# Re-staging of the layer-1 bias split through a DRAM scratch, and a new division of the early weight-chunk splits among ScalarE, GpSimd and VectorE

A Trainium2 kernel in raw Bass, reviewed for correctness before it was run.

## The reference

~~~python
import numpy as np
import jax
import jax.numpy as jnp
def _softmax(x, axis=-1):
    return jax.nn.softmax(x, axis=axis)
def _gelu(x):
    return jax.nn.gelu(x, approximate=True)
def _silu(x):
    return jax.nn.silu(x)
def _sigmoid(x):
    return jax.nn.sigmoid(x)
def _layernorm(x, axis=-1, eps=1e-05):
    m = jnp.mean(x, axis=axis, keepdims=True)
    v = jnp.var(x, axis=axis, keepdims=True)
    return (x - m) / jnp.sqrt(v + eps)
def _scatter_add(tgt, idx, src, axis=0):
    return tgt.at[idx].add(src)
def _segment_sum(src, seg, n):
    return jax.ops.segment_sum(src, seg, n)
kernel_name = 'mk_adaln_ffn_d1_seqx_r4_291817'
def setup_inputs(seed: int=0):
    np.random.seed(seed)
    _w = jnp.asarray
    def _rec_inputs():
        import jax
        import jax.numpy as jnp
        _rk = jax.random.key(seed)
        x = 7.22e-05 + 1 * jax.random.normal(jax.random.fold_in(_rk, 1), (2, 1024, 256), jnp.float32)
        _lenS = 1024 - jax.random.randint(jax.random.fold_in(_rk, 7), (2,), 0, max(1, 1024 // 4) + 1, jnp.int32)
        _lenS2 = 1024 - jax.random.randint(jax.random.fold_in(_rk, 8), (2,), 0, max(1, 1024 // 4) + 1, jnp.int32)
        cond_8 = jax.random.uniform(jax.random.fold_in(_rk, 11), (2, 8), jnp.float32, 0.0, 0.999837)
        return (x, cond_8)
    x, cond_8 = _rec_inputs()
    def _L0_cond_setup():
        import jax, jax.numpy as jnp
        import numpy as np
        key = jax.random.key(seed)
        k1, k2, k3, k4, k5 = jax.random.split(key, 5)
        B, N, T, O, G = (32, 64, 256, 256, 8)
        x = jax.random.normal(k1, (B, N, T), dtype=jnp.float32)
        y = jax.random.uniform(k2, (B, G), dtype=jnp.float32)
        weight = jax.random.normal(k3, (G, O, T), dtype=jnp.float32) * (1.0 / np.sqrt(T))
        mask = jax.random.uniform(k4, (O, T), dtype=jnp.float32)
        bias = jax.random.normal(k5, (O,), dtype=jnp.float32)
        return {'x': x, 'y': y, 'weight': weight, 'mask': mask, 'bias': bias}
    _L0_cond_all = _L0_cond_setup()
    _L0_cond_in = {k: v for k, v in _L0_cond_all.items() if k in ('weight', 'mask', 'bias')}
    del _L0_cond_all
    def _L0_ffn_setup():
        import jax, jax.numpy as jnp
        import numpy as np
        B, S, D, H, E = (4, 512, 256, 1024, 8)
        key = jax.random.key(seed)
        ks = jax.random.split(key, 8)
        s_d = 1.0 / np.sqrt(D)
        s_h = 1.0 / np.sqrt(H)
        return {'x': jax.random.normal(ks[0], (B, S, D), dtype=jnp.float32), 'gate_w': jax.random.uniform(ks[1], (E, D), jnp.float32, -s_d, s_d), 'gate_b': jax.random.uniform(ks[2], (E,), jnp.float32, -s_d, s_d), 'w1': jax.random.uniform(ks[3], (E, H, D), jnp.float32, -s_d, s_d), 'b1': jax.random.uniform(ks[4], (E, H), jnp.float32, -s_d, s_d), 'w2': jax.random.uniform(ks[5], (E, D, H), jnp.float32, -s_h, s_h), 'b2': jax.random.uniform(ks[6], (E, D), jnp.float32, -s_h, s_h)}
    _L0_ffn_all = _L0_ffn_setup()
    _L0_ffn_in = {k: v for k, v in _L0_ffn_all.items() if k in ('gate_w', 'gate_b', 'w1', 'b1', 'w2', 'b2')}
    del _L0_ffn_all
    return {'x': x, 'cond_8': cond_8, 'L0_cond_weight': _L0_cond_in['weight'], 'L0_cond_mask': _L0_cond_in['mask'], 'L0_cond_bias': _L0_cond_in['bias'], 'L0_ffn_gate_w': _L0_ffn_in['gate_w'], 'L0_ffn_gate_b': _L0_ffn_in['gate_b'], 'L0_ffn_w1': _L0_ffn_in['w1'], 'L0_ffn_b1': _L0_ffn_in['b1'], 'L0_ffn_w2': _L0_ffn_in['w2'], 'L0_ffn_b2': _L0_ffn_in['b2']}
def reference(x, cond_8, L0_cond_weight, L0_cond_mask, L0_cond_bias, L0_ffn_gate_w, L0_ffn_gate_b, L0_ffn_w1, L0_ffn_b1, L0_ffn_w2, L0_ffn_b2):
    import jax
    import jax.numpy as jnp
    def _L0_cond_ref(x, y, weight, mask, bias):
        import jax, jax.numpy as jnp
        import numpy as np
        masked_w = weight * mask[None, :, :]
        w_bot = jnp.einsum('bg,got->bot', y, masked_w)
        return jnp.einsum('bnt,bot->bno', x, w_bot) + bias
    def _L0_ffn_ref(x, gate_w, gate_b, w1, b1, w2, b2):
        import jax, jax.numpy as jnp
        import numpy as np
        B, S, D, H, E = (4, 512, 256, 1024, 8)
        b, s, d = x.shape
        xf = x.reshape(-1, d)
        logits = xf @ gate_w.T + gate_b
        top1 = jnp.argmax(logits, axis=-1)
        out = jnp.zeros_like(xf)
        n_experts = w1.shape[0]
        for e in range(n_experts):
            h = jax.nn.relu(xf @ w1[e].T + b1[e])
            y = h @ w2[e].T + b2[e]
            out = out + jnp.where((top1 == e)[:, None], y, jnp.zeros((), y.dtype))
        return out.reshape(b, s, d)
    x = x + _L0_ffn_ref(_L0_cond_ref(x, cond_8, L0_cond_weight, L0_cond_mask, L0_cond_bias), L0_ffn_gate_w, L0_ffn_gate_b, L0_ffn_w1, L0_ffn_b1, L0_ffn_w2, L0_ffn_b2)
    return x
_drawn_inputs = setup_inputs
def setup_inputs(seed=0):
    import zlib
    import numpy as np
    out = dict(_drawn_inputs(seed))
    spreads = {}
    factors = {'L0_ffn_b1': 4.216, 'L0_ffn_b2': 3.278}
    for name, (base, spread) in spreads.items():
        noise = np.random.default_rng([zlib.crc32(name.encode()), seed]).standard_normal(out[name].shape)
        drawn = base * np.exp(spread * noise) if base else spread * noise
        out[name] = jnp.asarray(drawn.astype(out[name].dtype))
    for name, factor in factors.items():
        out[name] = (out[name] * factor).astype(out[name].dtype)
    return out
~~~

## The kernel before

This version passed the check below.

Parts that the change does not touch are left out, as marked.

~~~python
from contextlib import ExitStack
import concourse.bass as bass
from concourse import mybir
ALU = mybir.AluOpType
ACT = mybir.ActivationFunctionType
AX = mybir.AxisListType
F32 = mybir.dt.float32
F16 = mybir.dt.float16
BF16 = mybir.dt.bfloat16
I32 = mybir.dt.int32
P = 128
B, S, D = 2, 1024, 256
E, H, G = 8, 1024, 8
TOK = B * S
TT = TOK // P
TPB = S // P
KD = D // P
KH = H // P
SLOT_TILES = TOK // P + E - 1
ST = SLOT_TILES + 1
NT = SLOT_TILES + 3
CW = KD * D
CH = 1024
CPL = D * H // P // CH
CPE = 2 * CPL
CHUNKS = E * CPE
AHEAD = 2
POOL_SPLITS = 6
LOADED = 3 * CPE
EARLY = 8
PER_PAIR, PER_FIRST = 3, 2
WSCALE = 64.0
RING = 4
HALF = KH * P // 2
SURE = TOK // P
LOOPS = (SURE - 2) // RING
AFTER = 2 + LOOPS * RING
STORES = ((0, 6), (6, 11), (11, 14), (14, 16))
B1_ROWS = 36
X16_PLACE = LOADED + AHEAD
B1_PLACE = X16_PLACE + 4
XC = 512
def build(nc, x_t, x_rows, cond_y, cond_w, cond_mask, cond_bias, gate_t, gate_b, w_all, b1_t, b2, out):
    xf_rows = nc.dram_tensor("xf_rows", [TOK, D], F32, kind="Internal").ap()
    with ExitStack() as ctx:
        def sb(name, shape, dt=F32):
            return ctx.enter_context(nc.sbuf_tensor(name, shape, dt))
        def sem(name):
            return ctx.enter_context(nc.semaphore(name))
        wsp = sb("wsp", [P, (CHUNKS + AHEAD) * 2 * CH], F16)
        def place32(n):
            return wsp[:, bass.ds(n * 2 * CH, 2 * CH)].bitcast(F32)
        def hi_of(n):
            return wsp[:, bass.ds(n * 2 * CH, CH)]
        def lo_of(n):
            return wsp[:, bass.ds(n * 2 * CH + CH, CH)]
        at = (CHUNKS + AHEAD - 2 * CPE) * 2 * CH
        condw = wsp[:, at:at + CPE * 2 * CH].bitcast(F32).rearrange("p (g n) -> p g n", g=G)
        at += CPE * 2 * CH
        xT = wsp[:, at:at + CPE * 2 * CH].bitcast(F32).rearrange("p (k n) -> p k n", k=KD)
        x16 = wsp[:, X16_PLACE * 2 * CH:(X16_PLACE + 4) * 2 * CH].rearrange("p (a k n) -> p a k n", a=2, k=KD)
        stage = sb("stage", [P, TT * D + 5 * CW])
        xf = stage[:, 0:TT * D].rearrange("p (t n) -> p t n", n=D)
# ... lines 64 to 69 left out
        mask = stage[:, at:at + CW]
        w1s = stage[:, 0:2 * CPL * CH].bitcast(F16).rearrange("p (b n) -> p b n", b=2)
        w2s = stage[:, 2 * CPL * CH:3 * CPL * CH].bitcast(F16).rearrange("p (b n) -> p b n", b=2)
        hT = sb("hT", [P, 2, 2, KH * P], F16)
        products = hT[:, :, :, :].rearrange("p b a n -> p (b a n)").bitcast(F32).rearrange("p (r n) -> p r n", n=CW)
        logits_t = hT[0:E, :, :, :].rearrange("p b a n -> p (b a n)").bitcast(F32)
        b2_all = sb("b2_all", [P, E, D])
        y_all = sb("y_all", [P, B * G])
        gate = sb("gate", [P, KD, E])
        bias_col = sb("bias_col", [P, KD])
        gate_w = sb("gate_w", [P, B, KD * E])
        logit_bias = sb("logit_bias", [E, 1])
        gate_bias = sb("gate_bias", [E, 1])
        b1_parts = sb("b1_parts", [B1_ROWS, E, 2, P], F16)
        chunk_of = sb("chunk_of", [B1_ROWS, 4, P], F16)
        b1_raw = place32(B1_PLACE)[0:B1_ROWS, :], place32(B1_PLACE + 1)[0:B1_ROWS, :]
        ident = sb("ident", [P, P])
        ones = sb("ones", [P, E * TT])
        before = sb("before", [P, P], BF16)
        ones_h = sb("ones_h", [P, P], BF16)
        iota_r = sb("iota_r", [P, P], BF16)
        e_less_8 = sb("e_less_8", [P, E])
        tile_no = sb("tile_no", [P, ST])
        tile_at = sb("tile_at", [P, NT])
        usual_goal = sb("usual_goal", [P, NT])
        tok_tile = sb("tok_tile", [P, TT])
        part_no = sb("part_no", [P, 1])
        best = sb("best", [P, TT])
# ... lines 98 to 128 left out
        psum = ctx.enter_context(nc.psum_tensor("psum", [P, 8, 512], F32))
# ... lines 130 to 176 left out
        experts_known = sem("experts_known")
        routed = sem("routed")
        x_in = [sem(f"x_in{n}") for n in range(RING)]
        res_in = [sem(f"res_in{n}") for n in range(RING)]
        stored = [sem(f"stored{n}") for n in range(RING)]
        res_ready = sem("res_ready")
        xT_ps = sem("xT_ps")
        xhi_ready = sem("xhi_ready")
        xlo_ready = sem("xlo_ready")
        w1_ready = sem("w1_ready")
        w2_ready = sem("w2_ready")
        h_ps = sem("h_ps")
        b1_scaled = sem("b1_scaled")
        hhi_ready = sem("hhi_ready")
        hlo_ready = sem("hlo_ready")
        y_ps = sem("y_ps")
        y_ready = sem("y_ready")
        N_CONST = 12
        RANKS_AFTER = 2
        HIGH_AFTER = (0, 1, 5, 9, 12)
        def b1_flat(row, n):
            return b1_parts[row:row + 4, n * E // 2:(n + 1) * E // 2, :, :].rearrange("p e q m -> p (e q m)")
        def late(i, n):
            return not isinstance(i, int) or i >= n
        class Plan:
            def __init__(self, eng, i):
                word = eng.value_load(tile_plan[0:1, bass.ds(i + 1, 1)], min_val=0, max_val=(1 << 18) - 1)
                self.expert, self.next_expert = word & 7, (word >> 3) & 7
                self.goal, self.next_goal = (word >> 6) & 31, (word >> 11) & 31
                self.same, self.next_same = (word >> 16) & 1, (word >> 17) & 1
        def following_plan(eng, i, plan):
            return None if isinstance(i, int) and i == SLOT_TILES - 1 else Plan(eng, i + 1)
        def split_chunks(eng, split, done, goal):
            more = goal - done
            with eng.If(more > 0):
                with eng.Fori(0, more) as m:
                    split(nc.s_assert_within(done + m, 0, CHUNKS - EARLY - 1, skip_runtime_bounds_check_because=
                                             "done + m < goal, which is at most CHUNKS - EARLY"))
            with eng.Else():
                eng.nop()
# ... lines 217 to 234 left out
            for i in range(AFTER, SLOT_TILES):
                plan = tile(i, i % 2, i % RING, i // RING + 1, plan)
        block = ctx.enter_context(nc.Block())
        @block.sync
        def _(sp):
            sp.dma_start(y_all[:, :], cond_y.partition_broadcast(P)).then_inc(ld_y, 16)
            for n in range(4):
                sp.dma_start(condw[:, 2 * n:2 * n + 2, :], cond_w[n]).then_inc(ld_cw[n], 16)
                if n == 0:
                    sp.dma_start(mask, cond_mask).then_inc(ld_mask, 16)
            for b in range(B):
                sp.dma_start(xT[:, :, b * S:(b + 1) * S], x_t[:, :, b * S:(b + 1) * S]).then_inc(ld_x[b], 16)
            for row in (0, 32):
                for n in range(2):
                    sp.dma_start(b1_raw[n][row:row + 4, :], b1_t[n]).then_inc(ld_b1, 16)
            def load_chunk(e, q):
                src = w_all[bass.ds(e, 1), :, q * CH:(q + 1) * CH].rearrange("o p n -> (o p) n")
                sp.dma_start(place32(e * CPE + q + AHEAD), src).then_inc(ld_chunk[q], 16)
            def confirm(q, turn):
                sp.wait_ge(ld_chunk[q], 16 * turn)
                sp.sem_inc(landed, 1)
            def store_rows(n):
                t, end = STORES[n]
                sp.wait_ge(rows_ready, end)
                sp.dma_start(xf_rows[t * P:end * P, :].rearrange("(t p) d -> p t d", p=P),
                             xf[:, t:end, :]).then_inc(rows_stored[n], 16)
            for q in range(CPE):
                load_chunk(0, q)
            for e in range(1, LOADED // CPE):
                for q in range(CPE):
                    confirm(q, e)
                    load_chunk(e, q)
            sp.dma_start(b2_all[:, :, :], b2.partition_broadcast(P)).then_inc(ld_b2, 16)
            for q in range(CPE):
                confirm(q, LOADED // CPE)
            for n in range(len(STORES)):
                store_rows(n)
            sp.wait_ge(x_in[1], 16)
            sp.wait_ge(wbot0_ready, 1)
            sp.wait_ge(wbot1_ready, 1)
            sp.wait_ge(rows_ps, TT)
            sp.wait_ge(b1_ready, 1)
            for n in range(len(STORES)):
                sp.wait_ge(rows_stored[n], 16)
            load_chunk(LOADED // CPE, 0)
            load_chunk(LOADED // CPE, 1)
            with sp.Fori(LOADED // CPE, E - 1) as e:
                for q in range(CPE):
                    confirm(q, e + 1)
                    load_chunk(e + (q + 2) // CPE, (q + 2) % CPE)
            for q in range(CPE):
                confirm(q, E)
                if q + 2 < CPE:
                    load_chunk(E - 1, q + 2)
        @block.gpsimd
        def _(pool):
            g = nc.gpsimd
            g.memset(ident[:, :], 0.0).then_inc(pool_step, 1)
            g.memset(ones_h[:, :], 1.0).then_inc(pool_step, 1)
            pool.wait_ge(pool_step, 2)
            g.affine_select(out=ident[:, :], in_=ident[:, :], compare_op=ALU.not_equal, fill=1.0, base=0,
                            pattern=[[-1, P]], channel_multiplier=1).then_inc(consts, 1)
            g.memset(ones[:, :], 1.0).then_inc(consts, 1)
            g.memset(b1_parts[:, :, :, :], 0.0).then_inc(consts, 1)
            g.memset(chunk_of[:, :, :], 0.0).then_inc(pool_step, 1)
            for n, row in enumerate((0, 32)):
                pool.wait_ge(pool_step, n + 3)
                g.affine_select(out=chunk_of[row:row + 4, :, :], in_=chunk_of[row:row + 4, :, :],
                                compare_op=ALU.not_equal, fill=1.0, base=0, pattern=[[-1, 4], [0, P]],
                                channel_multiplier=1).then_inc(pool_step, 1)
            pool.wait_ge(pool_step, 5)
            acc = wbot[:, 1, :, :].rearrange("p k n -> p (k n)")
            for n in range(1, 4):
                pool.wait_ge(product_ready, n + 1)
                g.tensor_tensor(acc, products[:, 0, :] if n == 1 else acc, products[:, n, :], ALU.add).then_inc(cond_sum, 1)
                pool.wait_ge(cond_sum, n)
            g.affine_select(out=before[:, :], in_=ones_h[:, :], compare_op=ALU.is_gt, fill=0.0, base=0,
                            pattern=[[1, P]], channel_multiplier=-1).then_inc(consts, 1)
            def iota(t, pattern, base=0, cm=0):
                g.iota(t, pattern, base=base, channel_multiplier=cm,
                       allow_small_or_imprecise_dtypes=True).then_inc(consts, 1)
            iota(iota_r[:, :], [[1, P]])
            iota(e_less_8[:, :], [[1, E]], base=-E)
            iota(tile_no[:, :], [[1, ST]])
            iota(tile_at[:, :], [[P, NT]], base=-P)
            iota(tok_tile[:, :], [[1, TT]], base=-TT)
            iota(part_no[:, :], [[0, 1]], cm=1)
            iota(usual_goal[:, :], [[PER_PAIR, NT // 2], [PER_FIRST, 2]], base=-PER_FIRST)
            pool.wait_ge(x16_hi_ready, 1)
            g.tensor_tensor(x16[:, 1, :, 0:S], xT[:, :, 0:S], x16[:, 0, :, 0:S], ALU.subtract).then_inc(x16_lo_ready[0], 1)
            g.memset(same[:, :], 0.0).then_inc(consts, 1)
            g.memset(xg[:, :, :], 0.0).then_inc(pool_step, 1)
            g.memset(res[:, :, :], 0.0).then_inc(pool_step, 1)
            for n in range(POOL_SPLITS):
                pool.wait_ge(hi_ready, n + 1)
                raw = place32(n + AHEAD)
                g.tensor_scalar(raw, raw, WSCALE, 1.0, ALU.mult, ALU.mult).then_inc(raw_scaled, 1)
                pool.wait_ge(raw_scaled, n + 1)
                g.tensor_tensor(lo_of(n), raw, hi_of(n), ALU.subtract).then_inc(lo_pool, 1)
            def token(i):
                return bass.IndirectOffsetOnAxis(ap=tok_of_slot[:, i:i + 1], axis=0)
            def gather_x(i):
                if i >= RING:
                    pool.wait_ge(xT_ps, i - RING + 1)
                g.indirect_dma_start(xg[:, i % RING, :], None, xf_rows, token(i),
                                     bounds_check=TOK - 1, oob_is_err=False).then_inc(x_in[i % RING], 16)
            def gather_res(i):
                if i >= RING:
                    pool.wait_ge(stored[i % RING], 16 * (i // RING))
                g.indirect_dma_start(res[:, i % RING, :], None, x_rows, token(i),
                                     bounds_check=TOK - 1, oob_is_err=False).then_inc(res_in[i % RING], 16)
            def add_b2(i):
                e = pool.value_load(tile_expert[0:1, i:i + 1], min_val=0, max_val=E - 1)
                pool.wait_ge(res_in[i % RING], 16 * (i // RING + 1))
                g.tensor_tensor(res[:, i % RING, :], res[:, i % RING, :],
                                b2_all[:, bass.ds(e, 1), :].rearrange("p a n -> p (a n)"), ALU.add).then_inc(res_ready, 1)
            def scatter(i):
                pool.wait_ge(y_ready, i + 1)
                g.indirect_dma_start(out, token(i), res[:, i % RING, :], None,
                                     bounds_check=TOK - 1, oob_is_err=False).then_inc(stored[i % RING], 16)
            pool.wait_ge(pool_step, 7)
            for n in range(len(STORES)):
                pool.wait_ge(rows_stored[n], 16)
            pool.wait_ge(routed, 1)
            for i in range(RING):
                gather_x(i)
            gather_res(0)
            pool.wait_ge(ld_b2, 16)
            pool.wait_ge(experts_known, 1)
            used = load_used(pool)
            for i in range(SLOT_TILES + 2):
                if_used(pool, used, i + RING, lambda: gather_x(i + RING))
                if_used(pool, used, i + 1, lambda: gather_res(i + 1))
                if_used(pool, used, i, lambda: add_b2(i))
                if i >= 2:
                    if_used(pool, used, i - 2, lambda: scatter(i - 2))
            for i in range(SURE - RING, SLOT_TILES):
                if_used(pool, used, i, lambda: pool.wait_ge(stored[i % RING], 16 * (i // RING + 1)))
        @block.scalar
        def _(act):
            a = nc.scalar
            act.dma_start(gate[:, :, :], gate_t).then_inc(ld_small, 16)
            act.dma_start(bias_col[:, :], cond_bias.rearrange("(k p) -> p k", p=P),
                          allow_slow_non_contiguous=True).then_inc(ld_small, 16)
            act.dma_start(gate_bias[:, :], gate_b.rearrange("(e o) -> e o", o=1),
                          allow_slow_non_contiguous=True).then_inc(ld_small, 16)
            act.wait_ge(ld_y, 16)
            for n in range(4):
                if n % 2 == 0:
                    act.wait_ge(ld_cw[n // 2], 16)
                a.mul(products[:, n, :], condw[:, n, :], y_all[:, G + n:G + n + 1]).then_inc(product_ready, 1)
            def high(n):
                act.wait_ge(landed, n + 1)
                if n >= POOL_SPLITS + AHEAD:
                    act.wait_ge(lo_dve, n - AHEAD + 1 - POOL_SPLITS)
                elif n >= AHEAD:
                    act.wait_ge(lo_pool, n - AHEAD + 1)
                a.mul(hi_of(n), place32(n + AHEAD), WSCALE).then_inc(hi_ready, 1)
            def x_high(b):
                act.wait_ge(ld_x[b], 16)
                a.copy(x16[:, 0, :, b * S:(b + 1) * S], xT[:, :, b * S:(b + 1) * S]).then_inc(x16_hi_ready, 1)
            def gate_w_out(b):
                act.wait_ge(gate_ps, b + 1)
                a.copy(gate_w[:, b, :], ps_gate[b]).then_inc(gate_w_ready, 1)
            def w_t_out(b):
                act.wait_ge(wT_ps, b + 1)
                a.mul(w_t[:, b, 0, :], ps_wT[b], WSCALE).then_inc(wT_ready, 1)
            def high(n):
                act.wait_ge(landed, n + 1)
                if n >= POOL_SPLITS + AHEAD:
                    act.wait_ge(lo_dve, n - AHEAD + 1 - POOL_SPLITS)
                elif n >= AHEAD:
                    act.wait_ge(lo_pool, n - AHEAD + 1)
                a.mul(hi_of(n), place32(n + AHEAD), WSCALE).then_inc(hi_ready, 1)
            gate_w_out(0)
            act.wait_ge(ld_small, 48)
            act.wait_ge(gate_bias_ps, 1)
            a.activation(logit_bias[:, :], ps_gate_bias, ACT.Identity, bias=gate_bias[:, 0:1]).then_inc(logit_bias_ready, 1)
            x_high(0)
            w_t_out(0)
            high(0)
            gate_w_out(1)
            x_high(1)
            w_t_out(1)
            high(1)
            act.wait_ge(ld_b1, 64)
            act.wait_ge(consts, N_CONST)
            for row in (0, 32):
                for n in range(2):
                    a.mul(b1_flat(row, n), b1_raw[n][row:row + 4, :], WSCALE).then_inc(b1_scaled, 1)
            for t in range(TT):
                act.wait_ge(rows_ps, t + 1)
                a.mul(xf[:, t, :], ps_rows[t % 4], 1.0 / WSCALE).then_inc(rows_ready, 1)
                if t in HIGH_AFTER:
                    high(B + HIGH_AFTER.index(t))
            def high_late(m):
                act.wait_ge(landed, m + EARLY + 1)
                act.wait_ge(lo_late, m + 1)
                a.mul(hi_of(m + EARLY), place32(m + EARLY + AHEAD), WSCALE).then_inc(hi_ready, 1)
            for n in range(B + len(HIGH_AFTER), EARLY):
                high(n)
            act.wait_ge(experts_known, 1)
            def w2_copy(i, b, plan):
                act.wait_ge(hi_ready, plan.goal + EARLY)
                if late(i, 2):
                    act.wait_ge(y_ps, i - 1)
# ... lines 441 to 452 left out
            def x_hi(i, b):
# ... lines 454 to 456 left out
                for k in range(KD):
                    last = a.activation(xs[:, b, 0, k * P:(k + 1) * P], ps_xT[:, k * P:(k + 1) * P], ACT.Identity,
                                        bias=bias_col[:, k:k + 1])
                last.then_inc(xhi_ready, 1)
            def h_hi(i, b):
                if late(i, 2):
# ... lines 463 to 480 left out
        def _(dve):
# ... lines 482 to 496 left out
            dve.wait_ge(ld_mask, 16)
            v.tensor_tensor(acc, acc, mask, ALU.mult).then_inc(wbot0_ready, 1)
            acc = wbot[:, 1, :, :].rearrange("p k n -> p (k n)")
            dve.wait_ge(cond_sum, 3)
            for n in range(4, G):
                then(v.scalar_tensor_tensor(acc, condw[:, n, :], y_all[:, G + n:G + n + 1], acc, ALU.mult, ALU.add))
            v.tensor_tensor(acc, acc, mask, ALU.mult).then_inc(wbot1_ready, 1)
            def logits_t_out(n):
                dve.wait_ge(logits_t_ps, n + 1)
                v.tensor_scalar(logits_t[:, n * XC:(n + 1) * XC], ps_logits_t[n], logit_bias[:, 0:1], None,
                                ALU.add).then_inc(logits_t_ready, 1)
            def w_t_low(b):
                dve.wait_ge(wT_ready, b + 1)
                v.scalar_tensor_tensor(w_t[:, b, 1, :], ps_wT[b], WSCALE, w_t[:, b, 0, :],
                                       ALU.mult, ALU.subtract).then_inc(wT_lo_ready, 1)
            dve.wait_ge(logit_bias_ready, 1)
            logits_t_out(0)
            logits_t_out(1)
            w_t_low(0)
            dve.wait_ge(x16_hi_ready, 2)
            v.tensor_tensor(x16[:, 1, :, S:2 * S], xT[:, :, S:2 * S], x16[:, 0, :, S:2 * S],
                            ALU.subtract).then_inc(x16_lo_ready[1], 1)
            logits_t_out(2)
            w_t_low(1)
            logits_t_out(3)
            def low(n):
                dve.wait_ge(hi_ready, n + 1)
                v.scalar_tensor_tensor(lo_of(n), place32(n + AHEAD), WSCALE, hi_of(n),
                                       ALU.mult, ALU.subtract).then_inc(lo_dve if n < EARLY - AHEAD else lo_late, 1)
            def low_late(m):
                dve.wait_ge(hi_ready, m + EARLY + 1)
                v.scalar_tensor_tensor(lo_of(m + EARLY), place32(m + EARLY + AHEAD), WSCALE, hi_of(m + EARLY),
                                       ALU.mult, ALU.subtract).then_inc(lo_late, 1)
            def over_e(t):
                return t.unsqueeze(2).to_broadcast([P, TT, E])
            e_bc = e_less_8[:, :].unsqueeze(1).to_broadcast([P, TT, E])
            dve.wait_ge(logits_ps, 1)
            logits = ps_logits.rearrange("p (t e) -> p t e", e=E)
            dve.wait_ge(consts, N_CONST)
            then(v.tensor_reduce(best[:, :], logits, AX.X, ALU.max))
            then(v.tensor_tensor(pick[:, :, :], logits, over_e(best[:, :]), ALU.is_equal))
# ... lines 538 to 567 left out
            v.tensor_tensor(tok_rhs[:, :, ST:2 * ST], sel[:, :, :],
                            tok_tile[:, :].unsqueeze(2).to_broadcast([P, TT, ST]), ALU.mult).then_inc(tok_rhs_ready, 1)
            for t in range(TT):
                v.tensor_scalar(oh_slot[:, t, :], iota_r[:, :], slot_lo[:, t:t + 1], None, ALU.is_equal).then_inc(tok_rhs_ready, 1)
# ... lines 572 to 577 left out
            then(v.tensor_reduce(tile_e[:, :], past[:, :, :], AX.X, ALU.add))
            then(v.tensor_scalar(tile_e[:, :], tile_e[:, :], float(E - 1), None, ALU.min))
            v.tensor_copy(tile_expert[:, :], tile_e[:, 1:1 + ST])
            then(v.tensor_scalar(goal_f[:, 0, :], tile_e[:, :], float(CPE), float(CPE - EARLY), ALU.mult, ALU.add))
            then(v.tensor_tensor(goal_f[:, 0, :], goal_f[:, 0, :], usual_goal[:, :], ALU.max))
            then(v.tensor_scalar(goal_f[:, 1, :], goal_f[:, 0, :], float(CHUNKS - EARLY), 0.0, ALU.min, ALU.max))
            v.tensor_tensor(same[:, 2:NT], tile_e[:, 2:NT], tile_e[:, 0:NT - 2], ALU.is_equal)
            then(v.tensor_scalar(tiles_used[:, 0:1], ends[:, E - 1:E], 1.0, None, ALU.mult))
            v.tensor_scalar(tiles_used[:, 1:2], tiles_used[:, 0:1], 7, None, ALU.logical_shift_right)
            v.scalar_tensor_tensor(packed[:, 0, :], tile_e[:, 1:1 + ST], 8.0, tile_e[:, 0:ST], ALU.mult, ALU.add)
            then(v.scalar_tensor_tensor(packed[:, 1, :], goal_f[:, 1, 2:2 + ST], 32.0, goal_f[:, 1, 1:1 + ST], ALU.mult, ALU.add))
            v.scalar_tensor_tensor(packed[:, 2, :], packed[:, 1, :], 64.0, packed[:, 0, :], ALU.mult, ALU.add)
            then(v.scalar_tensor_tensor(packed[:, 3, :], same[:, 1:1 + ST], 2.0, same[:, 0:ST], ALU.mult, ALU.add))
            then(v.scalar_tensor_tensor(tile_plan[:, :], packed[:, 3, :], 65536.0, packed[:, 2, :], ALU.mult, ALU.add))
            v.nop().then_inc(experts_known, 1)
            dve.wait_ge(b1_scaled, 4)
            for n in range(2):
                last = v.scalar_tensor_tensor(b1_flat(32, n), b1_raw[n][32:36, :], WSCALE, b1_flat(32, n),
                                              ALU.mult, ALU.subtract)
            last.then_inc(b1_ready, 1)
            for n in range(POOL_SPLITS, EARLY):
                low(n)
            dve.wait_ge(lo_pool, POOL_SPLITS)
            dve.wait_ge(experts_known, 1)
            dve.wait_ge(routed, 1)
            for n in range(len(STORES)):
                dve.wait_ge(rows_stored[n], 16)
            dve.wait_ge(tok_ps, 1)
            def w1_copy(i, b, plan):
                dve.wait_ge(lo_late, plan.goal + AHEAD)
                if late(i, 2):
                    dve.wait_ge(h_ps, 2 * i - 2)
                def copy():
                    v.tensor_copy(w1s[:, b, :], wsp[:, bass.ds(plan.next_expert * (CPE * 2 * CH), CPL * 2 * CH)]).then_inc(w1_ready, 1)
                if late(i, 2):
# ... lines 613 to 619 left out
            def x_lo(i, b):
                dve.wait_ge(xhi_ready, i + 1)
                for k in range(KD):
                    last = v.scalar_tensor_tensor(xs[:, b, 1, k * P:(k + 1) * P], ps_xT[:, k * P:(k + 1) * P],
                                                  bias_col[:, k:k + 1], xs[:, b, 0, k * P:(k + 1) * P],
                                                  ALU.add, ALU.subtract)
                last.then_inc(xlo_ready, 1)
            def h_lo(i, b):
                for q in range(2):
                    dve.wait_ge(hhi_ready, 2 * i + q + 1)
                    v.scalar_tensor_tensor(hT[:, b, 1, q * HALF:(q + 1) * HALF], ps_h[b][q], 0.0,
                                           hT[:, b, 0, q * HALF:(q + 1) * HALF], ALU.max, ALU.subtract).then_inc(hlo_ready, 1)
            def y_out(i, b, r):
                dve.wait_ge(y_ps, i + 1)
                dve.wait_ge(res_ready, i + 1)
                v.scalar_tensor_tensor(res[:, r, :], ps_y[b], 1.0 / (WSCALE * WSCALE), res[:, r, :],
                                       ALU.mult, ALU.add).then_inc(y_ready, 1)
            plan = Plan(dve, -1)
            split_chunks(dve, low_late, 0, plan.goal)
# ... lines 639 to 655 left out
        def _(pe):
            t_ = nc.tensor
            def turn_w(b):
                pe.wait_ge([wbot0_ready, wbot1_ready][b], 1)
                for kt in range(KD):
                    for ko in range(KD):
                        last = t_.transpose(ps_wT[b][:, kt * D + ko * P:kt * D + ko * P + P],
                                            wbot[:, b, ko, kt * P:kt * P + P], ident[:, :])
                last.then_inc(wT_ps, 1)
            def fold_gate(b):
                for kt in range(KD):
                    for ko in range(KD):
                        last = t_.matmul(ps_gate[b][:, kt * E:(kt + 1) * E], wbot[:, b, ko, kt * P:kt * P + P],
                                         gate[:, ko, :], start=(ko == 0), stop=(ko == KD - 1))
                last.then_inc(gate_ps, 1)
            def rows(t):
                b = t // TPB
                if t % TPB == 0:
                    pe.wait_ge(wT_ready, b + 1)
                    pe.wait_ge(wT_lo_ready, b + 1)
                    pe.wait_ge(x16_lo_ready[b], 1)
                if t >= 4:
                    pe.wait_ge(rows_ready, t - 3)
                for k in range(KD):
                    for xp, wp in ((0, 0), (0, 1), (1, 0)):
                        last = t_.matmul(ps_rows[t % 4], x16[:, xp, k, t * P:(t + 1) * P],
                                         w_t[:, b, wp, k * D:(k + 1) * D], start=(k + xp + wp == 0),
                                         stop=(k == KD - 1 and xp == 1))
                last.then_inc(rows_ps, 1)
            def gate_logits(b):
                pe.wait_ge(ld_x[b], 16)
                pe.wait_ge(gate_w_ready, b + 1)
                for n in range(b * S // XC, (b + 1) * S // XC):
                    for k in range(KD):
                        last = t_.matmul(ps_logits_t[n], gate_w[:, b, k * E:(k + 1) * E], xT[:, k, n * XC:(n + 1) * XC],
                                         start=(k == 0), stop=(k == KD - 1))
                    last.then_inc(logits_t_ps, 1)
            def turn_logits(n):
                pe.wait_ge(logits_t_ready, n + 1)
                for t in range(n * XC // P, (n + 1) * XC // P):
                    last = t_.transpose(ps_logits[:, t * E:(t + 1) * E], logits_t[:, t * P:(t + 1) * P], ident[0:E, 0:E])
                return last
            def keep_clock_up(n):
                for _ in range(n):
                    t_.matmul(psum[:, 6, :], ones_h[:, :], ones_h[:, :].unsqueeze(1).to_broadcast([P, 4, P]),
                              start=True, stop=True)
            pe.wait_ge(consts, 2)
            pe.wait_ge(ld_cw[2], 16)
            keep_clock_up(10)
# ... lines 705 to 708 left out
            for ko in range(KD):
                last = t_.matmul(ps_gate_bias, gate[:, ko, :], bias_col[:, ko:ko + 1], start=(ko == 0), stop=(ko == KD - 1))
            last.then_inc(gate_bias_ps, 1)
            gate_logits(0)
            pe.wait_ge(wbot1_ready, 1)
# ... lines 714 to 717 left out
            for n in range(TOK // XC):
                last = turn_logits(n)
            last.then_inc(logits_ps, 1)
            for t in range(RANKS_AFTER):
                rows(t)
            pe.wait_ge(oh_ready, 1)
            pe.wait_ge(consts, N_CONST)
            oh_f = oh[:, :, :].rearrange("p e t -> p (e t)")
            t_.matmul(ps_prefix, before[:, :], oh_f, start=True, stop=True)
            t_.matmul(ps_count, ones_h[:, :], oh_f, start=True, stop=True).then_inc(rank_ps, 1)
            for t in range(RANKS_AFTER, TT):
                rows(t)
            for t in range(TT):
                pe.wait_ge(tok_rhs_ready, t + 2)
                last = t_.matmul(ps_tok, oh_slot[:, t, :], tok_rhs[:, t, :], start=(t == 0), stop=(t == TT - 1))
            last.then_inc(tok_ps, 1)
            pe.wait_ge(routed, 1)
            pe.wait_ge(experts_known, 1)
            pe.wait_ge(b1_ready, 1)
            pe.wait_ge(rows_ready, TT)
            keep_clock_up(21)
            def turn_x(i, b, r, turn):
                pe.wait_ge(x_in[r], 16 * turn)
                if late(i, 1):
                    pe.wait_ge(xlo_ready, i)
                for k in range(KD):
                    last = t_.transpose(ps_xT[:, k * P:(k + 1) * P], xg[:, r, k * P:(k + 1) * P], ident[:, :])
                last.then_inc(xT_ps, 1)
            def layer1(i, b):
                e = pe.value_load(tile_expert[0:1, bass.ds(i, 1)], min_val=0, max_val=E - 1)
                pe.wait_ge(w1_ready, i + 1)
                pe.wait_ge(xlo_ready, i + 1)
                if late(i, 2):
                    pe.wait_ge(hlo_ready, 2 * i - 2)
                for c in range(KH):
                    if c % 4 == 0:
                        t_.matmul(ps_h[b][c // 4], b1_parts[:, bass.ds(e, 1), c // 4, :].rearrange("p o m -> p (o m)"),
# ... lines 755 to 761 left out
                    if c % 4 == 3:
                        last.then_inc(h_ps, 1)
            def layer2(i, b):
                e = pe.value_load(tile_expert[0:1, bass.ds(i, 1)], min_val=0, max_val=E - 1)
# ... lines 766 to 769 left out
                for c in range(KH):
# ... lines 771 to 773 left out
                    for hp, w in ((0, high), (1, high), (0, low)):
                        last = t_.matmul(ps_y[b], hT[:, b, hp, c * P:(c + 1) * P], w,
                                         start=(c == 0 and w is high and hp == 0), stop=(c == KH - 1 and w is low))
                last.then_inc(y_ps, 1)
            turn_x(0, 0, 0, 1)
            used = load_used(pe)
# ... lines 780 to 787 left out
def kernel(x, cond_8, L0_cond_weight, L0_cond_mask, L0_cond_bias, L0_ffn_gate_w, L0_ffn_gate_b,
# ... lines 789 to 794 left out
    x, y, cw, cm, cb, gw, gb, w1, b1, w2, b2 = map(np.asarray, (
        x, cond_8, L0_cond_weight, L0_cond_mask, L0_cond_bias, L0_ffn_gate_w, L0_ffn_gate_b,
        L0_ffn_w1, L0_ffn_b1, L0_ffn_w2, L0_ffn_b2))
    rows = x.reshape(TOK, D)
    w1_l = w1.transpose(0, 2, 1).reshape(E, KD, P, H).transpose(0, 2, 1, 3).reshape(E, P, D * H // P)
    w2_l = w2.transpose(0, 2, 1).reshape(E, KH, P, D).transpose(0, 2, 1, 3).reshape(E, P, D * H // P)
    arrays = {
        "x_t": c(rows.T.reshape(KD, P, TOK).transpose(1, 0, 2)),
        "x_rows": c(rows),
        "cond_y": c(y.reshape(B * G)),
        "cond_w": c(cw.reshape(4, 2, KD, P, D).transpose(0, 3, 1, 2, 4).reshape(4, P, 2, CW)),
        "cond_mask": c(cm.reshape(KD, P, D).transpose(1, 0, 2).reshape(P, CW)),
        "cond_bias": c(cb),
        "gate_t": c(gw.T.reshape(KD, P, E).transpose(1, 0, 2)),
        "gate_b": c(gb),
        "w_all": c(np.concatenate([w1_l, w2_l], axis=2)),
        "b1_t": c(b1.reshape(2, E // 2, 2, 4, P).transpose(0, 3, 1, 2, 4).reshape(2, 4, E // 2 * 2 * P)),
        "b2": c(b2),
    }
    nc = bacc.Bacc("TRN2", target_bir_lowering=False, num_devices=1)
    args = [nc.dram_tensor(n, a.shape, mybir.dt.from_np(a.dtype), kind="ExternalInput").ap() for n, a in arrays.items()]
    out = nc.dram_tensor("out", (TOK, D), F32, kind="ExternalOutput").ap()
    build(nc, *args, out)
    r = run_bass_kernel_spmd(nc, [arrays], core_ids=[0])
    return r.results[0]["out"].reshape(B, S, D)
~~~

## The change

The layer-1 bias is loaded once as a compact [64, 128] tile, split early into fp16 high and low parts, stored to a small DRAM scratch, and reloaded in the row layout that the bias matmul needs. This takes the bias work off the busy middle of the ScalarE and VectorE programs. One fewer weight chunk is split before routing finishes (`EARLY = 7`), so the high copies are spread more thinly through the row loop. GpSimd keeps its six low-part splits, and the semaphore counts are adapted to the new boundary between early and late chunks.

~~~diff
--- before.py
+++ after.py
@@ -26,9 +26,9 @@
 CHUNKS = E * CPE
 AHEAD = 2
 POOL_SPLITS = 6
 LOADED = 3 * CPE
-EARLY = 8
+EARLY = 7
 PER_PAIR, PER_FIRST = 3, 2
 WSCALE = 64.0
 RING = 4
 HALF = KH * P // 2
@@ -37,12 +37,12 @@
 AFTER = 2 + LOOPS * RING
 STORES = ((0, 6), (6, 11), (11, 14), (14, 16))
 B1_ROWS = 36
 X16_PLACE = LOADED + AHEAD
-B1_PLACE = X16_PLACE + 4
 XC = 512
-def build(nc, x_t, x_rows, cond_y, cond_w, cond_mask, cond_bias, gate_t, gate_b, w_all, b1_t, b2, out):
+def build(nc, x_t, x_rows, cond_y, cond_w, cond_mask, cond_bias, gate_t, gate_b, w_all, b1, b2, out):
     xf_rows = nc.dram_tensor("xf_rows", [TOK, D], F32, kind="Internal").ap()
+    b1_scratch = nc.dram_tensor("b1_scratch", [2, E * KH, P], F16, kind="Internal").ap()
     with ExitStack() as ctx:
         def sb(name, shape, dt=F32):
             return ctx.enter_context(nc.sbuf_tensor(name, shape, dt))
         def sem(name):
@@ -81,9 +81,10 @@
         logit_bias = sb("logit_bias", [E, 1])
         gate_bias = sb("gate_bias", [E, 1])
         b1_parts = sb("b1_parts", [B1_ROWS, E, 2, P], F16)
         chunk_of = sb("chunk_of", [B1_ROWS, 4, P], F16)
-        b1_raw = place32(B1_PLACE)[0:B1_ROWS, :], place32(B1_PLACE + 1)[0:B1_ROWS, :]
+        b1_raw = sb("b1_raw", [E * KH, P])
+        b1_split = sb("b1_split", [E * KH, 2, P], F16)
         ident = sb("ident", [P, P])
         ones = sb("ones", [P, E * TT])
         before = sb("before", [P, P], BF16)
         ones_h = sb("ones_h", [P, P], BF16)
@@ -185,18 +186,18 @@
         xlo_ready = sem("xlo_ready")
         w1_ready = sem("w1_ready")
         w2_ready = sem("w2_ready")
         h_ps = sem("h_ps")
-        b1_scaled = sem("b1_scaled")
+        b1_high = sem("b1_high")
+        b1_low = sem("b1_low")
+        b1_stored = sem("b1_stored")
         hhi_ready = sem("hhi_ready")
         hlo_ready = sem("hlo_ready")
         y_ps = sem("y_ps")
         y_ready = sem("y_ready")
         N_CONST = 12
         RANKS_AFTER = 2
-        HIGH_AFTER = (0, 1, 5, 9, 12)
-        def b1_flat(row, n):
-            return b1_parts[row:row + 4, n * E // 2:(n + 1) * E // 2, :, :].rearrange("p e q m -> p (e q m)")
+        HIGH_AFTER = (1, 6, 10)
         def late(i, n):
             return not isinstance(i, int) or i >= n
         class Plan:
             def __init__(self, eng, i):
@@ -243,11 +244,8 @@
                 if n == 0:
                     sp.dma_start(mask, cond_mask).then_inc(ld_mask, 16)
             for b in range(B):
                 sp.dma_start(xT[:, :, b * S:(b + 1) * S], x_t[:, :, b * S:(b + 1) * S]).then_inc(ld_x[b], 16)
-            for row in (0, 32):
-                for n in range(2):
-                    sp.dma_start(b1_raw[n][row:row + 4, :], b1_t[n]).then_inc(ld_b1, 16)
             def load_chunk(e, q):
                 src = w_all[bass.ds(e, 1), :, q * CH:(q + 1) * CH].rearrange("o p n -> (o p) n")
                 sp.dma_start(place32(e * CPE + q + AHEAD), src).then_inc(ld_chunk[q], 16)
             def confirm(q, turn):
@@ -263,18 +261,25 @@
             for e in range(1, LOADED // CPE):
                 for q in range(CPE):
                     confirm(q, e)
                     load_chunk(e, q)
+            sp.wait_ge(b1_low, 1)
+            sp.dma_start(b1_scratch.rearrange("a r m -> r a m"), b1_split[:, :, :]).then_inc(b1_stored, 16)
             sp.dma_start(b2_all[:, :, :], b2.partition_broadcast(P)).then_inc(ld_b2, 16)
             for q in range(CPE):
                 confirm(q, LOADED // CPE)
+            sp.wait_ge(consts, N_CONST)
+            sp.wait_ge(b1_stored, 16)
+            for part in range(2):
+                sp.dma_start(b1_parts[32 * part:32 * part + 4, :, :, :],
+                             b1_scratch[part].rearrange("(e q c) m -> c e q m", e=E, q=2)).then_inc(b1_ready, 16)
             for n in range(len(STORES)):
                 store_rows(n)
             sp.wait_ge(x_in[1], 16)
             sp.wait_ge(wbot0_ready, 1)
             sp.wait_ge(wbot1_ready, 1)
             sp.wait_ge(rows_ps, TT)
-            sp.wait_ge(b1_ready, 1)
+            sp.wait_ge(b1_ready, 32)
             for n in range(len(STORES)):
                 sp.wait_ge(rows_stored[n], 16)
             load_chunk(LOADED // CPE, 0)
             load_chunk(LOADED // CPE, 1)
@@ -319,19 +324,19 @@
             iota(tile_at[:, :], [[P, NT]], base=-P)
             iota(tok_tile[:, :], [[1, TT]], base=-TT)
             iota(part_no[:, :], [[0, 1]], cm=1)
             iota(usual_goal[:, :], [[PER_PAIR, NT // 2], [PER_FIRST, 2]], base=-PER_FIRST)
-            pool.wait_ge(x16_hi_ready, 1)
-            g.tensor_tensor(x16[:, 1, :, 0:S], xT[:, :, 0:S], x16[:, 0, :, 0:S], ALU.subtract).then_inc(x16_lo_ready[0], 1)
             g.memset(same[:, :], 0.0).then_inc(consts, 1)
             g.memset(xg[:, :, :], 0.0).then_inc(pool_step, 1)
             g.memset(res[:, :, :], 0.0).then_inc(pool_step, 1)
+            pool.wait_ge(x16_hi_ready, 1)
+            g.tensor_tensor(x16[:, 1, :, 0:S], xT[:, :, 0:S], x16[:, 0, :, 0:S], ALU.subtract).then_inc(x16_lo_ready[0], 1)
             for n in range(POOL_SPLITS):
                 pool.wait_ge(hi_ready, n + 1)
                 raw = place32(n + AHEAD)
                 g.tensor_scalar(raw, raw, WSCALE, 1.0, ALU.mult, ALU.mult).then_inc(raw_scaled, 1)
                 pool.wait_ge(raw_scaled, n + 1)
-                g.tensor_tensor(lo_of(n), raw, hi_of(n), ALU.subtract).then_inc(lo_pool, 1)
+                g.tensor_tensor(lo_of(n), raw, hi_of(n), ALU.subtract).then_inc(lo_pool if n < EARLY - AHEAD else lo_late, 1)
             def token(i):
                 return bass.IndirectOffsetOnAxis(ap=tok_of_slot[:, i:i + 1], axis=0)
             def gather_x(i):
                 if i >= RING:
@@ -375,10 +380,13 @@
             a = nc.scalar
             act.dma_start(gate[:, :, :], gate_t).then_inc(ld_small, 16)
             act.dma_start(bias_col[:, :], cond_bias.rearrange("(k p) -> p k", p=P),
                           allow_slow_non_contiguous=True).then_inc(ld_small, 16)
+            act.dma_start(b1_raw[:, :], b1).then_inc(ld_b1, 16)
             act.dma_start(gate_bias[:, :], gate_b.rearrange("(e o) -> e o", o=1),
                           allow_slow_non_contiguous=True).then_inc(ld_small, 16)
+            act.wait_ge(ld_b1, 16)
+            a.mul(b1_split[:, 0, :], b1_raw[:, :], WSCALE).then_inc(b1_high, 1)
             act.wait_ge(ld_y, 16)
             for n in range(4):
                 if n % 2 == 0:
                     act.wait_ge(ld_cw[n // 2], 16)
@@ -411,18 +419,13 @@
             act.wait_ge(gate_bias_ps, 1)
             a.activation(logit_bias[:, :], ps_gate_bias, ACT.Identity, bias=gate_bias[:, 0:1]).then_inc(logit_bias_ready, 1)
             x_high(0)
             w_t_out(0)
+            x_high(1)
+            gate_w_out(1)
             high(0)
-            gate_w_out(1)
-            x_high(1)
             w_t_out(1)
             high(1)
-            act.wait_ge(ld_b1, 64)
-            act.wait_ge(consts, N_CONST)
-            for row in (0, 32):
-                for n in range(2):
-                    a.mul(b1_flat(row, n), b1_raw[n][row:row + 4, :], WSCALE).then_inc(b1_scaled, 1)
             for t in range(TT):
                 act.wait_ge(rows_ps, t + 1)
                 a.mul(xf[:, t, :], ps_rows[t % 4], 1.0 / WSCALE).then_inc(rows_ready, 1)
                 if t in HIGH_AFTER:
@@ -508,8 +511,11 @@
             def w_t_low(b):
                 dve.wait_ge(wT_ready, b + 1)
                 v.scalar_tensor_tensor(w_t[:, b, 1, :], ps_wT[b], WSCALE, w_t[:, b, 0, :],
                                        ALU.mult, ALU.subtract).then_inc(wT_lo_ready, 1)
+            dve.wait_ge(b1_high, 1)
+            v.scalar_tensor_tensor(b1_split[:, 1, :], b1_raw[:, :], WSCALE, b1_split[:, 0, :],
+                                   ALU.mult, ALU.subtract).then_inc(b1_low, 1)
             dve.wait_ge(logit_bias_ready, 1)
             logits_t_out(0)
             logits_t_out(1)
             w_t_low(0)
@@ -589,16 +595,11 @@
             v.scalar_tensor_tensor(packed[:, 2, :], packed[:, 1, :], 64.0, packed[:, 0, :], ALU.mult, ALU.add)
             then(v.scalar_tensor_tensor(packed[:, 3, :], same[:, 1:1 + ST], 2.0, same[:, 0:ST], ALU.mult, ALU.add))
             then(v.scalar_tensor_tensor(tile_plan[:, :], packed[:, 3, :], 65536.0, packed[:, 2, :], ALU.mult, ALU.add))
             v.nop().then_inc(experts_known, 1)
-            dve.wait_ge(b1_scaled, 4)
-            for n in range(2):
-                last = v.scalar_tensor_tensor(b1_flat(32, n), b1_raw[n][32:36, :], WSCALE, b1_flat(32, n),
-                                              ALU.mult, ALU.subtract)
-            last.then_inc(b1_ready, 1)
             for n in range(POOL_SPLITS, EARLY):
                 low(n)
-            dve.wait_ge(lo_pool, POOL_SPLITS)
+            dve.wait_ge(lo_pool, min(POOL_SPLITS, EARLY - AHEAD))
             dve.wait_ge(experts_known, 1)
             dve.wait_ge(routed, 1)
             for n in range(len(STORES)):
                 dve.wait_ge(rows_stored[n], 16)
@@ -731,12 +732,12 @@
                 pe.wait_ge(tok_rhs_ready, t + 2)
                 last = t_.matmul(ps_tok, oh_slot[:, t, :], tok_rhs[:, t, :], start=(t == 0), stop=(t == TT - 1))
             last.then_inc(tok_ps, 1)
             pe.wait_ge(routed, 1)
+            pe.wait_ge(rows_ready, TT)
+            keep_clock_up(14)
             pe.wait_ge(experts_known, 1)
-            pe.wait_ge(b1_ready, 1)
-            pe.wait_ge(rows_ready, TT)
-            keep_clock_up(21)
+            pe.wait_ge(b1_ready, 32)
             def turn_x(i, b, r, turn):
                 pe.wait_ge(x_in[r], 16 * turn)
                 if late(i, 1):
                     pe.wait_ge(xlo_ready, i)
@@ -807,9 +808,9 @@
         "cond_bias": c(cb),
         "gate_t": c(gw.T.reshape(KD, P, E).transpose(1, 0, 2)),
         "gate_b": c(gb),
         "w_all": c(np.concatenate([w1_l, w2_l], axis=2)),
-        "b1_t": c(b1.reshape(2, E // 2, 2, 4, P).transpose(0, 3, 1, 2, 4).reshape(2, 4, E // 2 * 2 * P)),
+        "b1": c(b1.reshape(E * KH, P)),
         "b2": c(b2),
     }
     nc = bacc.Bacc("TRN2", target_bir_lowering=False, num_devices=1)
     args = [nc.dram_tensor(n, a.shape, mybir.dt.from_np(a.dtype), kind="ExternalInput").ap() for n, a in arrays.items()]
~~~

## The check

The check is the build for the chip, then a run in the instruction-level simulator with its race detector on. The run must end, and the outputs must be finite and agree with the reference within bounds. The ways it can end:

A. it passes
B. a data race: two accesses to the same memory (SBUF, PSUM or DRAM) that nothing orders, a PSUM bank conflict among them
C. a semaphore race: a wait that different increments can meet, or an increment or clear that is not ordered with a wait and can change what the wait sees
D. deadlock or hang: instructions wait on each other for ever, whether the build finds the cycle, the simulator stops, or the run times out
E. NaN or inf turns up in an output or on the way
F. wrong values: finite, but they differ from the reference by more than the check allows
G. a read of memory that was never written or still holds another tile's data, or an access out of bounds
H. the build refuses the kernel: no space, an operand or instruction that the hardware rules do not allow, or a check of the builder such as low-precision accumulation
I. the chip stops the program with an error

## The review, before the run

**Constants.** CPE = 4, CHUNKS = 32, AHEAD = 2, POOL_SPLITS = 6. EARLY goes from 8 to 7, so EARLY - AHEAD goes from 6 to 5.

**High parts.** `high(0)` and `high(1)` run first, three run from `HIGH_AFTER = (1, 6, 10)`, then `range(5, 7)` gives two more: seven in all. The largest wait is `lo_pool >= 5` for n = 6. GpSimd increments `lo_pool` for n = 0..4, which is five. No hang here, and `dve.wait_ge(lo_pool, min(6, 5))` is reachable.

**Goals.** A tile's goal is at least 4e + 4 - 7, so goal + EARLY is at least 4e + 4 and covers all four chunks of the expert. The clip at 25 fits five bits. The last late place is 24 + 7 + 2 = 33, inside `wsp`.

**Low parts: the place of least trust.** Before, `lo_late` was incremented by VectorE only, by `low(6)`, `low(7)` and then `low_late`. Now GpSimd's n = 5 goes to `lo_late` through `lo_pool if n < EARLY - AHEAD else lo_late`, and VectorE's `low(6)` goes there too. The total of two still equals AHEAD, so `dve.wait_ge(lo_late, plan.goal + AHEAD)` is sound: it needs both.

`high_late(0)` is not like that. It waits `lo_late >= 1`, then writes `hi_of(7)`. Place 7 holds raw chunk 5 (`place32(5 + AHEAD)`), which GpSimd scales in place and then subtracts from. The wait must therefore mean "GpSimd's chunk 5 is done".

Nothing orders VectorE's `low(6)` after that. `low(6)` waits `hi_ready >= 7`, and `high(6)` waits `lo_pool >= 5`, which is only GpSimd's chunk 4. GpSimd's chunk 5 and the chain `high(6)` → `low(6)` start from the same point. GpSimd needs a 1024-column scale plus a two-input subtract, roughly 3 µs. ScalarE and VectorE need about 1 µs each, so VectorE can well increment first if it is already past `experts_known`.

VectorE's later waits (`lo_pool` at 5, `routed`, `rows_stored`) do not name chunk 5 and stand after `low(6)` anyway. ScalarE waits only `experts_known` before its visible late work. Tile 1's usual goal is 1, so `high_late(0)` does run. `Plan(i)` carries only the goals of tiles i+1 and i+2, so this first late split belongs in the prologue, before any `h_ps` wait could bring in the ordering through `w1_copy`. Part of that prologue is not shown. Either engine's increment can meet the wait, and behind it lies a real overwrite of place 7.

**Bias path.** `b1_raw` is loaded on ScalarE's queue with `ld_b1` 16. The order is `b1_high` → VectorE → `b1_low` → store → `b1_stored` 16 → two loads → `b1_ready` 32, and both waiters want the full 32. The rearrange `"(e q c) m -> c e q m"` gives chunk q*4 + c, the same layout as the old host transpose. The memset of `b1_parts` is covered by `sp.wait_ge(consts, N_CONST)`. The increments of `consts` are 1 + 1 + 1 + 1 + 7 + 1 = 12. Safe.

**SP order.** The wait on `b1_low` comes after eight chunks are confirmed. Highs need at most seven, and `b1_low` depends only on first loads. No cycle.

**ScalarE reorder.** `gate_w_out(1)` and `x_high(1)` keep their own waits. The dropped `consts` wait guarded only `b1_parts`. Safe.

**`keep_clock_up(14)` before `experts_known`.** It writes bank 6 after `routed` and `rows_ready` TT. The visible work between routing and `experts_known` reads SBUF tensors. Likely safe.

**GpSimd reorder.** `pool_step` still reaches 7; `same` is set before VectorE uses it. Safe.

**Space.** `b1_raw` and `b1_split` add 1 KiB per partition. The budget is fairly full, so a small risk remains.

**Numerics.** 64·b1 stays under 17, and the split is the same high plus low as before.

A 13%, B 15%, C 62%, D 2%, E 1%, F 2%, G 1%, H 4%, I 0%.

Forecast: C

## The result

The version failed with a semaphore race.

~~~text
SemaphoreRace: Activation (I-7832) waits for semaphore $146 lo_late >= 1, which can be met by Pool (I-290) (incremented it to 1) and also by DVE (I-3081) (incremented it to 2): on hardware the wait may pass after either.
~~~

## The repair

A later version passed the same check. Against the failing version:

~~~diff
--- before.py
+++ after.py
@@ -19,19 +19,19 @@
 SLOT_TILES = TOK // P + E - 1
 ST = SLOT_TILES + 1
 NT = SLOT_TILES + 3
 CW = KD * D
 CH = 1024
 CPL = D * H // P // CH
 CPE = 2 * CPL
 CHUNKS = E * CPE
 AHEAD = 2
-POOL_SPLITS = 6
+POOL_SPLITS = 5
 LOADED = 3 * CPE
 EARLY = 7
 PER_PAIR, PER_FIRST = 3, 2
 WSCALE = 64.0
 RING = 4
 HALF = KH * P // 2
 SURE = TOK // P
 LOOPS = (SURE - 2) // RING
 AFTER = 2 + LOOPS * RING
~~~

## Why

**What changed.** `EARLY` goes from 8 to 7 while `POOL_SPLITS` stays at 6. In the version before, EARLY - AHEAD was 6, equal to `POOL_SPLITS`. All six GpSimd splits fed `lo_pool`, and every increment of `lo_late` came from VectorE. Now EARLY - AHEAD is 5, one below `POOL_SPLITS`, so one GpSimd split falls on the late side of the boundary.

The edited line sends it there: `.then_inc(lo_pool if n < EARLY - AHEAD else lo_late, 1)`. GpSimd's n = 0..4 raise `lo_pool` and its n = 5 raises `lo_late`. VectorE's `for n in range(POOL_SPLITS, EARLY)` is now n = 6 alone, and `low(6)` raises `lo_late` as well.

**The wait.** In `high_late(m)`, ScalarE executes `act.wait_ge(lo_late, m + 1)`. It is the only wait on `lo_late` in the ScalarE code shown, so the value 1 means m = 0. The instruction behind it writes `hi_of(7)`. Place 7 is also `place32(5 + AHEAD)`, the raw data of chunk 5. The wait must therefore mean that GpSimd has finished chunk 5.

**Why two increments can meet it.** GpSimd's chunk 5 waits `hi_ready >= 6`. `low(6)` waits `hi_ready >= 7`, and `high(6)` behind that waits `lo_pool >= 5`, which chunk 4 satisfies. None of these names chunk 5, and no line shown orders the two increments. In the simulated run Pool came first (to 1) and DVE second (to 2). The checker reports that either could have been first. That Pool's I-290 is chunk 5 and DVE's I-3081 is `low(6)` is read from the code, since these are the first increments of `lo_late` on each engine.

The wait `dve.wait_ge(lo_late, plan.goal + AHEAD)` is not the one reported. It needs `plan.goal + 2`: both of these increments and one for each late split up to the goal. That holds as long as VectorE has run no late split beyond that goal before the wait, which the lines left out would have to show.

**The repair.** The only line is `POOL_SPLITS = 5`. GpSimd now does n = 0..4, all on `lo_pool`. VectorE does `low(5)` and `low(6)`, both on `lo_late`. Then `lo_late >= 1` can be met only by `low(5)`, which is the last read of chunk 5's raw data in place 7, and VectorE issues the two in program order. `high(6)` still waits `lo_pool >= 5`, now GpSimd's last split. The total of `lo_late` before the late splits is still 2.

This is a cure, not a silencing. The missing ordering between the last read of place 7 and its reuse now exists. With these constants the conditional on GpSimd's split always picks `lo_pool`, and `min(POOL_SPLITS, EARLY - AHEAD)` is 5 as before, so both are harmless leftovers.

**Unrelated lines.** The repaired version keeps the bias path through `b1_scratch`, the `HIGH_AFTER` list, the reordered ScalarE and GpSimd steps and the moved `keep_clock_up`, and it passes. They have no part in the failure.

**Not settled.** The run stopped at the semaphore report. It does not show whether the checker would also have reported a data race on place 7, nor which engine would come first on hardware.

## On a chip

It could do harm if nothing in the prologue left out holds ScalarE back: if `low(6)` finishes first, ScalarE could then write `hi_of(7)` over the first half of place 7 while GpSimd is still scaling or reading chunk 5 there. That would silently spoil chunk 5's low part or chunk 7's high part. This rests on the code and on the Trainium skill's "Trainium Architecture — The Big Picture", which says that the engines run in parallel and synchronize only through semaphores; no chip run is shown.

## The review in hindsight

The forecast of C was right, and so was the place. The deciding step was not to stop at the total. The review noted that `lo_late` still sums to AHEAD, so VectorE's wait for `plan.goal + AHEAD` is sound, and then tested the smaller wait: "`high_late(0)` is not like that. It waits `lo_late >= 1`, then writes `hi_of(7)`." It next traced `low(6)` back through `high(6)` to `lo_pool >= 5` and found that this reaches chunk 4 and not chunk 5.

The goal arithmetic for tile 1 showed that the late split really runs, which the tool's wait on Activation confirms. The time estimates were not needed for the verdict. A wait that two unordered increments can meet is reported whichever arrives first, and in the run GpSimd did.

The review did not remark that the version before satisfied `POOL_SPLITS == EARLY - AHEAD`. That would have shown at once that the changed constant broke a relation the semaphores relied on.

## What to carry to other kernels

When a semaphore gains a second incrementing engine, check every wait value below the full total, because a partial count by itself no longer says which producer has finished. A correct sum says nothing about the waits that need less than all of it. When one of several related constants moves, list the relations that the old values satisfied and see which ones the semaphores depended on; here, with GpSimd's split line as edited, `POOL_SPLITS <= EARLY - AHEAD` is what keeps `lo_late` to one engine.
